# A change to a kernel

A Trainium2 kernel in raw Bass. Each change is traced through the code before it is run; then its result is given, and at the end why.

## The inputs

The reference program's inputs, by name, type and shape:

~~~text
x: float32 [6250, 128]
src: int32 [100000]
dst: int32 [100000]
edge_attr_4: float32 [100000, 4]
edge_attr_64: float32 [100000, 64]
edge_attr_8: float32 [100000, 8]
edge_weight: float32 [100000]
node_vec1: float32 [6250, 1]
L0_gnn_W: float32 [128, 128]
L0_gnn_gamma: float32 [128]
L0_gnn_beta: float32 [128]
L1_gnn_W_msg: float32 [128, 128]
L1_gnn_b_msg: float32 [128]
L1_gnn_W_upd: float32 [128, 128]
L1_gnn_b_upd: float32 [128]
L2_gnn_w1: float32 [320, 128]
L2_gnn_b1: float32 [128]
L2_gnn_w2: float32 [128, 128]
L2_gnn_b2: float32 [128]
L2_gnn_wg: float32 [320, 128]
L2_gnn_bg: float32 [128]
L2_gnn_wu: float32 [256, 128]
L2_gnn_bu: float32 [128]
L3_gnn_w_lin1_s: float32 [32, 32]
L3_gnn_w_lin1_v: float32 [32, 32]
L3_gnn_fc_w1: float32 [8, 64]
L3_gnn_fc_w2: float32 [64, 128]
L3_gnn_w_lin2_s: float32 [64, 32]
L3_gnn_w_lin2_v: float32 [64, 32]
~~~

## The kernel

This version passes the check below. Parts that the changes do not touch are left out, as marked.

~~~python
from contextlib import ExitStack
import concourse.bass as bass
from concourse import mybir
ALU = mybir.AluOpType
ACT = mybir.ActivationFunctionType
F32 = mybir.dt.float32
I32 = mybir.dt.int32
BF16 = mybir.dt.bfloat16
AX = mybir.AxisListType
P = 128
N = 6250
E = 100000
D = 128
NB = (N + P - 1) // P
NBT = NB + 1
ROWS = (E + P - 1) // P
EPAD = ROWS * P
RING = 16
GROUP = RING // 2
# ... lines 20 to 26 stand in the diff
EPS = 1e-5
MUL = 32
SILU_NORM = 1.6791767923989418
# ... lines 30 to 36 stand in the diff
    with ExitStack() as ctx:
        ctx.enter_context(nc.allow_non_contiguous_dma(reason="single columns and interleaved weights, once each"))
        def sb(name, shape, dt=F32):
            return ctx.enter_context(nc.sbuf_tensor(name, shape, dt))
        def sem(name):
            return ctx.enter_context(nc.semaphore(name))
        def dram(name, shape, dt=F32):
            return nc.dram_tensor(name, shape, dt, kind="Internal").ap()
        e_src, e_dst, e_w = dram("e_src", [EPAD, 1], I32), dram("e_dst", [EPAD, 1], I32), dram("e_w", [EPAD, 1])
        e_a4, e_a8, e_a64 = dram("e_a4", [EPAD, 4]), dram("e_a8", [EPAD, 8]), dram("e_a64", [EPAD, 64])
        blk_f, blk_i, bin_next = dram("blk_f", [E, 1]), dram("blk_i", [E, 1], I32), dram("bin_next", [64, 1])
        sums = [dram(f"sums{k}", [(NBT + 1) * P, 128]) for k in range(COPIES)]
        table = [None, dram("table1", [NBT * P, 128]),
                 dram("table2", [NBT * P, 256]), dram("table3", [NBT * P, 128])]
        X = sb("X", [P, NBT, D])
        big = sb("big", [P, BIGW])
        Tz = big[:, 0:NBT * 128].rearrange("p (b f) -> p b f", f=128)
        acc = [big[:, 0:NBT * 128].rearrange("p (b f) -> p b f", f=128),
               big[:, 0:NBT * 129].rearrange("p (b f) -> p b f", f=129),
               big[:, 0:NBT * 128].rearrange("p (b f) -> p b f", f=128),
               big[:, 0:NBT * L3W].rearrange("p (b f) -> p b f", f=L3W)]
        Qp = big[:, NBT * 128:NBT * 512].bitcast(BF16).rearrange("p (b f) -> p b f", f=768)
        src_it = sb("src_it", [P, META], I32)
        rel_it = sb("rel_it", [P, META])
        blk_row = sb("blk_row", [1, LEAD + META], I32)
        row_row = sb("row_row", [1, LEAD + META], I32)
        G = sb("G", [P, RING, 256])
        idx = sb("idx", [P, RING], I32)
        oh = sb("oh", [P, RING, 128])
        ident, ones, iota = sb("ident", [P, P]), sb("ones", [P, P]), sb("iota", [P, P])
# ... lines 67 to 71 left out
        deg, rdeg = sb("deg", [P, NBT]), sb("rdeg", [P, NBT])
# ... lines 73 to 79 stand in the diff
        WORK = 7040
        work = sb("work", [P, WORK])
        def view(at, shape):
            n = 1
            for d in shape:
                n *= d
            assert at + n <= WORK
            v = work[:, at:at + n]
            if len(shape) == 2:
                return v.rearrange("p (a b) -> p a b", b=shape[1])
            if len(shape) == 3:
                return v.rearrange("p (a b c) -> p a b c", b=shape[1], c=shape[2])
            return v
        pre_s, sg = view(0, [4, 256]), view(1024, [8, 256])
        sil, silT = view(3072, [4, 128]), view(3584, [4, 128])
        msg, ohT = view(4096, [4, L3W]), view(5376, [4, 128])
        aT, a12 = view(5888, [4, 128]), view(6400, [RING, 12])
        w_it, to_spare = view(5888, [META]), view(1024 + 2048, [META])
        gam, bet, bn = view(6784, [D]), view(6912, [D]), view(0, [4, D])
        pre2, sg2 = view(0, [4, 256]), view(1024, [2, 4, 256])
        sil2, silT2, msg2 = view(3072, [4, 128]), view(3584, [4, 128]), view(4096, [2, 4, 128])
        ohT2 = view(5120, [256]).bitcast(BF16).rearrange("p (a b) -> p a b", b=128)
# ... lines 102 to 107 stand in the diff
        same = msg[:, :, 0:P]
# ... lines 109 to 111 left out
        def setup(shape, dt=F32):
# ... lines 113 to 132 left out
        bank = [ctx.enter_context(nc.psum_tensor(f"bank{i}", [P, 512], F32)) for i in range(8)]
# ... lines 134 to 137 left out
        blk_count, blocks_ready, blocks_out = sem("blk_count"), sem("blocks_ready"), sem("blocks_out")
        small_copied, a64_copied, tail_ready = sem("small_copied"), sem("a64_copied"), sem("tail_ready")
        sort_in, sort_out = [sem(f"sort_in{k}") for k in range(2)], [sem(f"sort_out{k}") for k in range(2)]
        sort_base, sort_bin = sem("sort_base"), sem("sort_bin")
# ... lines 142 to 150 stand in the diff
        out_done = sem("out_done")
        def Phase(name, names):
            return {n: sem(f"{name}_{n}") for n in names.split()}
        scattered = [sem(f"scattered{k}") for k in range(COPIES)]
        zeroed, sums_in = sem("zeroed"), sem("sums_in")
        EDGE = [Phase("l0", "idx_ready oh_ready t_done ev_done row_done w_done same_ready dup_done spare_done sum_done out_ready"),
# ... lines 157 to 164 stand in the diff
                Phase("post2", "s a h_ready a_ready t_done tT_ready mm_done sig_done final"),
                Phase("post3", "a_ready t_done tT_ready mm_done final")]
        barrier_no = {}
        def barrier(eng):
# ... lines 169 to 171 left out
        def held(eng, s, value):
            eng.wait_ge(s, value)
            eng.sem_inc(gate, 1)
        def edge_steps(eng, depth, top, body):
            top(0)
            for k in range(RING):
                body(k, k, 0, lambda lag: k >= lag)
            with eng.Fori(RING, ITEMS, RING) as turn:
                top(turn)
                for k in range(RING):
                    body(turn + k, k, turn, lambda lag: True)
            top(ITEMS)
            for k in range(depth):
                body(ITEMS + k, k, ITEMS, lambda lag: k < lag)
        def dma_value(per_item, before, turn, k, lag):
            uses = (turn if per_item == 16 else turn * (per_item // 16))
# ... lines 188 to 201 stand in the diff
                    top(ITEMS + 4 * k)
                body(QUADS + k, k, lambda lag: k < lag)
# ... lines 204 to 210 stand in the diff
            with eng.Fori(2, NBT // 2) as pair:
# ... lines 212 to 215 left out
        def at(a, b):
            return a[:, bass.ds(b, 1), :].rearrange("p o f -> p (o f)")
# ... lines 218 to 222 left out
        loads = [(wraw[:, 0, :], W0), (wraw[:, 1, :], Wmsg), (wraw[:, 2, :], Wupd),
                 (WPQ[:, 0:128], w1[0:128, :]), (WPQ[:, 128:256], wg[0:128, :]),
                 (WPQ[:, 256:384], w1[128:256, :]), (WPQ[:, 384:512], wg[128:256, :]),
# ... lines 226 to 232 stand in the diff
                 (gam[:], gamma.partition_broadcast(P)), (bet[:], beta.partition_broadcast(P)),
# ... lines 234 to 243 left out
        def _(sp):
# ... lines 245 to 262 left out
            def store_table(layer, before):
                u, wid = NBT * layer, table[layer].shape[1]
                def body(b, s, live):
                    sp.wait_ge(pre["evac"], b + (1 + u))
                    sp.dma_start(table[layer][bass.ds(b * P, P), :], out_s[:, s, 0:wid]).then_inc(stored[s], 16)
                block_steps(sp, 0, body)
                for s in range(2):
                    sp.wait_ge(stored[s], before + 16 * (NBT // 2))
# ... lines 271 to 288 stand in the diff
                with sp.Fori(RING, ITEMS, RING) as turn:
                    top(turn)
                    for k in range(RING):
                        held(sp, freed, turn + (k - RING + 1))
                        load(k, turn)
            def load_edge_rows():
                ph = EDGE[2]
                regs = [sp.alloc_register(f"erow_{k}") for k in range(RING)]
                def top(item):
                    sp.load(regs, row_row[0:1, bass.ds(item + LEAD, RING)])
                def body(q, k, live):
                    if live(2):
                        held(sp, ph["t_done"], q - 1)
# ... lines 302 to 319 stand in the diff
                    sp.dma_start(out[0:(NB - 1) * P, :].rearrange("(b p) d -> p b d", p=P), X[:, 0:NB - 1, :]).then_inc(out_done, 16)
# ... lines 321 to 335 left out
        def _(pool):
# ... lines 337 to 449 left out
            for k in range(COPIES):
                pool.wait_ge(scattered[k], 16 * (ITEMS // COPIES + 1))
            barrier(pool)
# ... lines 453 to 473 stand in the diff
        def _(pe):
# ... lines 475 to 497 left out
            def node_tables(layer):
# ... lines 499 to 502 left out
                def body(b, s, live):
# ... lines 504 to 508 left out
                    if live(1):
# ... lines 510 to 515 left out
                        for c in range(0, n, 256):
                            to, w = bank[2 + c // 128 + o][:, 0:min(n, 256)], min(n - c, 256)
                            mm = t.matmul(to, tT[:, o, 0:P], Wt[:, c:c + w], start=True, stop=bias is None)
                            if bias is not None:
                                mm = t.matmul(to, ones_b[0:3, :], bias[:, c:c + w], start=False, stop=True)
# ... lines 521 to 537 stand in the diff
                regs = [pe.alloc_register(f"zblk{k}") for k in range(RING)]
                def top(turn):
                    pe.load(regs, blk_row[0:1, bass.ds(turn + (LEAD - 4), RING)])
# ... lines 541 to 563 left out
            def edges2():
                ph = EDGE[2]
                regs = [pe.alloc_register(f"qblk{k}") for k in range(RING)]
                def top(item):
                    pe.load(regs, blk_row[0:1, bass.ds(item + (LEAD - 4), RING)])
                def body(q, k, live):
# ... lines 570 to 611 left out
                    if live(3):
                        if live(3 + 2):
                            pe.wait_ge(ph["acc_done"], 4 * q - 16)
                        pe.wait_ge(ph["msg_done"], q - 2)
                        for j in range(4):
# ... lines 617 to 653 stand in the diff
                parts = {1: [(src_s, 0, P, WuT[:])],
# ... lines 655 to 680 left out
            def batch_sums():
                for which, of in enumerate((acc[0], big[:, NBT * 128:2 * NBT * 128].rearrange("p (b f) -> p b f", f=128))):
                    pe.wait_ge(POST[0]["s"], 2 + which)
                    for b in range(NB):
                        rows = P if b < NB - 1 else N - (NB - 1) * P
                        mm = t.matmul(bank[which][:, 0:P], ones[0:rows, :], of[0:rows, b, :], start=(b == 0), stop=(b == NB - 1))
                    mm.then_inc(POST[0]["z"], 1)
# ... lines 688 to 694 stand in the diff
                    node_updates(layer)
        @block.scalar
        def _(act):
# ... lines 698 to 704 left out
            def node_tables(layer):
# ... lines 706 to 711 left out
                def body(b, s, live):
                    if live(0):
                        normed(pre, b, s, live(2), pre["t_done"], u)
                    if live(2):
                        act.wait_ge(pre["mm_done"], b + (u - 1))
                        if layer == 0:
                            a.activation(at(Tz, b - 2), bank[2 + s][:, 0:P], ACT.Copy).then_inc(pre["evac"], 1)
                            return
                        if live(2 + 2) or layer > 1:
                            act.wait_ge(stored[s], 16 * (NBT // 2) * (layer - 1) + (b - 2 - s) * 8)
                        if layer == 2:
                            a.activation(Qp[:, bass.ds(b - 2, 1), 0:256].rearrange("p o f -> p (o f)"), bank[4 + s][:, 0:256],
                                         ACT.Copy).then_inc(q_hi, 1)
# ... lines 725 to 731 stand in the diff
                def body(n, k, turn, live):
                    if live(2):
                        s = (k - 2) % RING
                        act.wait_ge(ph["t_done"], n - 2 + 1)
                        if live(2 + 4):
                            act.wait_ge(ph["row_done"], n - 2 - 3)
                        a.activation(ohT[:, s % 4, :], bank[s % 2][:, 0:P], ACT.Copy).then_inc(ph["ev_done"], 1)
                    if live(4):
                        s = (k - 4) % RING
                        act.wait_ge(ph["row_done"], n - 4 + 1)
                        if live(4 + 4):
                            act.wait_ge(ph["sum_done"], n - 4 - 3)
                        a.activation(scaled[:, s % 4, :], bank[2 + s % 2][:, 0:P], ACT.Copy,
                                     scale=w_it[:, bass.ds(n - 4, 1)]).then_inc(ph["w_done"], 1)
                edge_steps(act, 4, lambda turn: None, body)
                barrier(act)
            def edges2():
                ph = EDGE[2]
                def body(q, k, live):
# ... lines 751 to 755 left out
                    if live(1):
# ... lines 757 to 759 left out
                        a.activation(sg2[:, (k - 1) % 2, :, :], pre2, ACT.Sigmoid).then_inc(ph["sig_done"], 1)
                    if live(0):
                        act.wait_ge(ph["t_done"], q + 1)
                        if live(1):
# ... lines 764 to 799 stand in the diff
                if layer == 2:
                    act.wait_ge(ph["a"], 1)
                def body(b, s, live):
                    if live(0):
                        if layer < 3:
                            normed(ph, b, s, live(2), ph["final"] if layer == 1 else ph["t_done"])
                        if live(2):
                            act.wait_ge(ph["t_done"], b - 1)
                        of = acc[layer][:, bass.ds(b, 1), 0:wid].rearrange("p o f -> p (o f)")
                        scale = rdeg[:, bass.ds(b, 1)] if layer == 2 else 1.0
                        a.activation(src_s[:, s, 0:wid], of, ACT.Copy, scale=scale).then_inc(ph["a_ready"], 1)
                    if live(1) and layer == 2:
                        act.wait_ge(ph["mm_done"], b)
                        if live(1 + 2):
                            act.wait_ge(ph["final"], b - 2)
                        a.activation(sg_s[:, 1 - s, :], bank[3 - s][:, 0:P], ACT.Sigmoid).then_inc(ph["sig_done"], 1)
                block_steps(act, 1, body)
# ... lines 817 to 823 stand in the diff
                    barrier(act)
# ... lines 825 to 827 left out
        def _(dve):
# ... lines 829 to 913 left out
            dve.wait_ge(meta_T, 1)
# ... lines 915 to 922 stand in the diff
            v.tensor_tensor(br_p[0:1, 2, :], br_r, br_p[0:1, 1, :], ALU.subtract).then_inc(bias_split, 1)
# ... lines 924 to 948 left out
            def node_tables(layer):
# ... lines 950 to 965 left out
                def body(b, s, live):
# ... lines 967 to 971 left out
                    if live(2) and layer == 2:
# ... lines 973 to 979 left out
                        dve.wait_ge(q_step, 3 * b - 4)
# ... lines 981 to 1016 stand in the diff
                link(v.tensor_scalar(to_spare[:], src_it[:], -1.0, iota_p[:, 0:1], ALU.mult, ALU.add))
# ... lines 1018 to 1024 stand in the diff
                        if live(1 + 4):
# ... lines 1026 to 1058 left out
            def edges2():
                ph = EDGE[2]
# ... lines 1061 to 1085 stand in the diff
                            last = v.tensor_tensor(pre2[:, j::2, :], bank[1 + j][:, :].rearrange("p (a f) -> p a f", f=256),
                                                   G[:, p + j:p + 4:2, :], ALU.add)
                        last.then_inc(ph["add_done"], 1)
# ... lines 1089 to 1092 left out
                    if live(2):
                        dve.wait_ge(ph["m_done"], q - 1)
                        if live(4):
                            dve.wait_ge(ph["agg_done"], q - 3)
                        v.tensor_tensor(msg2[:, k % 2, :, :], bank[5][:, :].rearrange("p (a f) -> p a f", f=P),
                                        sg2[:, k % 2, :, P:2 * P], ALU.mult).then_inc(ph["msg_done"], 1)
# ... lines 1099 to 1139 stand in the diff
                wid = {1: P, 2: 2 * P, 3: 3 * P}[layer]
# ... lines 1141 to 1174 left out
            def batch_norm():
# ... lines 1176 to 1200 left out
                v.scalar_tensor_tensor(out=X[0:rows, NB - 1, :], in0=z[0:rows, NB - 1, :], scalar=0.0,
                                       in1=X[0:rows, NB - 1, :], op0=ALU.max, op1=ALU.add)
# ... lines 1203 to 1209 stand in the diff
                    node_updates(layer)
# ... lines 1211 to 1226 left out
    for i, (shape, dtype) in enumerate(_OUTS):
# ... lines 1228 to 1232 left out
~~~

## The check

Each version is built for the chip and then run in the instruction-level simulator with its race detector on. The run must end, and the outputs must be finite and agree with the reference within bounds. A version can fail by a data race, a semaphore race, a deadlock, NaN or inf, wrong values, a read of memory that it has not written, or a refusal by the build. The simulator fills memory that was never written with NaN and refuses most reads of bytes that still belong to an earlier tile. The race detector takes semaphore waits and drains, with what follows from them, as order. Queue order serves between TensorE's matmuls and transposes, except in the row-tile case below; on another engine it does not order a compute instruction's write after an earlier compute instruction's read, whatever the distance. It also counts as data races, when nothing orders them, two engines on one PSUM bank and 32-partition quadrant, reads included; two matmuls from different row tiles of one tiling mode into one bank and quadrant; and two Pool instructions in which different Q7 cores both read or both write the same 16 partitions, the cores being counted from each operand's start partition. A wait on an engine's compute instruction covers its earlier compute instructions. Most reads of SBUF or PSUM bytes last written under another tensor's name are refused, padding included.

## Change 1, to the kernel above

~~~diff
--- before.py
+++ after.py
@@ -20,7 +20,7 @@
 CHUNKS = (ROWS + NB - 1 + P - 1) // P
 ITEMS = (ROWS + NB - 1 + RING - 1) // RING * RING
 META = CHUNKS * P
-LEAD = 16
+LEAD = 32
 NOWHERE = NBT * P + 512
 EP, EC = 125, E // 125
 COPIES = 4
@@ -30,7 +30,7 @@
 L3W = 320
 BIGW = NBT * 512
 QUADS = ITEMS // 4
-assert ITEMS <= META and EP * EC == E and NBT % 2 == 0
+assert ITEMS <= META and EP * EC == E and NBT % 2 == 0 and QUADS % 8 == 0
 def gnn_layers(nc, x, src, dst, edge_attr_4, edge_attr_64, edge_attr_8, edge_weight,
                W0, gamma, beta, Wmsg, bmsg, Wupd, bupd, w1, b1, w2, b2, wg, bg, wu, bu,
                wl1s, wl1v, fc1, fc2, wl2s, wl2v, out):
@@ -73,7 +73,6 @@
         W0T, WmT, WuT = sb("W0T", [P, P]), sb("WmT", [P, P]), sb("WuT", [P, P])
         WPQ, We2, w2s, wus = sb("WPQ", [P, 512]), sb("We2", [P, 256]), sb("w2s", [P, P]), sb("wus", [P, 2, P])
         Wl1, Wl2 = sb("Wl1", [P, P]), sb("Wl2", [P, 3, P])
-        fc1s, fc2s = sb("fc1s", [8, 64]), sb("fc2s", [64, 128])
         bias3 = sb("bias3", [3, 4 * P + 512], BF16)
         BR_MSG, BR_UPD, BR_B2, BR_BU, BR_Q = 0, P, 2 * P, 3 * P, 4 * P
         dup, spare = sb("dup", [P, RING]), sb("spare", [P, RING])
@@ -102,6 +101,13 @@
         eT2 = view(5376, [2, 128])
         a64 = view(5632, [8, 64])
         rq = view(6144, [2, 256])
+        spare3 = big[:, NBT * L3W:BIGW]
+        fc1q = spare3[0:32, 0:256].rearrange("p (a b) -> p a b", b=P)
+        fc2q = spare3[:, 256:512]
+        pr3 = spare3[:, 512:2560].rearrange("p (s j c t f) -> p s j c t f", s=2, j=4, c=2, t=4)
+        msg3 = spare3[:, 2560:7680].rearrange("p (s j f) -> p s j f", s=4, j=4)
+        aT3, hid3 = view(0, [2, 128]), view(256, [2, 256])
+        a8q, a4q = view(768, [8, 4, 8]), view(1024, [8, 4, 4])
         hs, src_s, sg_s, out_s = sil[:, 0:2, :], msg[:, 0:2, :], silT[:, 0:2, :], pre_s[:, 0:2, :]
         tT = sg[:, 0:4, :].rearrange("p (s q) f -> p s (q f)", s=2)
         src_b = G[:, :, 0:P].bitcast(I32)
@@ -142,9 +148,10 @@
         sort_rank, sort_pos, sort_go = sem("sort_rank"), sem("sort_pos"), sem("sort_go")
         meta_rows, meta_rel, meta_T, meta_out = sem("meta_rows"), sem("meta_rel"), sem("meta_T"), sem("meta_out")
         gate = sem("gate")
-        gathered = [sem(f"gathered{k}") for k in range(RING)]
         attr_in = [sem(f"attr_in{k}") for k in range(RING)]
-        gather2 = [sem(f"gather2_{k}") for k in range(4)]
+        quad_in = [[sem(f"quad_in{layer}_{k}") for k in range(4)] for layer in (1, 2, 3)]
+        attr3 = [sem(f"attr3_{k}") for k in range(8)]
+        fc_zero, fc_in, fc_ready = sem("fc_zero"), sem("fc_in"), sem("fc_ready")
         attr2 = [sem(f"attr2_{k}") for k in range(2)]
         bias_split, bias_in, q_hi, q_step = sem("bias_split"), sem("bias_in"), sem("q_hi"), sem("q_step")
         stored = [sem(f"stored{k}") for k in range(2)]
@@ -157,8 +164,8 @@
                 Phase("l1", "oh_ready agg_done acc_done"),
                 Phase("l2", "oh_ready t_done ev_done pre_done add_done sig_done sil_done "
                             "t2_done ev2_done m_done msg_done agg_done acc_done"),
-                Phase("l3", "oh_ready t_done ev_done h_done sig_done hid_done w_done "
-                            "prod_done msg_done agg_done acc_done")]
+                Phase("l3", "oh_ready t_done ev_done h_done hid_done w_done "
+                            "prod_done vec_done es_done agg_done acc_done")]
         pre = Phase("pre", "stat ln_ready rstd_ready h_ready t_done tT_ready mm_done evac")
         POST = [Phase("post0", "s z a"),
                 Phase("post1", "s h_ready a_ready t_done tT_ready mm_done final"),
@@ -188,14 +195,15 @@
             return uses + before + per_item * ((k - lag) // RING + 1)
         G_USES = 16 * (ITEMS // RING)
         A_BEFORE = {0: 0, 3: 16 * (ITEMS // RING)}
-        def quad_steps(eng, depth, top, body):
+        def quad_steps(eng, depth, top, body, turn):
             for k in range(8):
                 if k % 4 == 0:
                     top(4 * k)
                 body(k, k, lambda lag: k >= lag)
-            with eng.Fori(8, QUADS, 4) as q:
-                top(q * 4)
-                for k in range(4):
+            with eng.Fori(8, QUADS, turn) as q:
+                for k in range(turn):
+                    if k % 4 == 0:
+                        top(q * 4 + 4 * k)
                     body(q + k, k, lambda lag: True)
             for k in range(depth):
                 if k % 4 == 0:
@@ -204,7 +212,7 @@
         def landed(each, ring, q, k, lag):
             if isinstance(q, int):
                 return each * ((q - lag) // ring + 1)
-            return (q - k % 4) * (each // ring) + each * ((k % 4 - lag) // ring + 1)
+            return (q - k) * (each // ring) + each * ((k - lag) // ring + 1)
         def block_steps(eng, depth, body):
             for b in range(4):
                 body(b, b % 2, lambda lag: b >= lag)
@@ -226,7 +234,6 @@
                  (We2[0:64, 0:128], w1[256:320, :]), (We2[0:64, 128:256], wg[256:320, :]),
                  (We2[64:128, 0:128], w1[256:320, :]), (We2[64:128, 128:256], wg[256:320, :]),
                  (w2s[:], w2), (wus[:, 0, :], wu[0:128, :]), (wus[:, 1, :], wu[128:256, :]),
-                 (fc1s[:], fc1), (fc2s[:], fc2),
                  (br[:, BR_MSG:BR_MSG + P], row(bmsg)), (br[:, BR_UPD:BR_UPD + P], row(bupd)),
                  (br[:, BR_B2:BR_B2 + P], row(b2)), (br[:, BR_BU:BR_BU + P], row(bu)),
                  (br[:, BR_Q + 256:BR_Q + 384], row(b1)), (br[:, BR_Q + 384:BR_Q + 512], row(bg)),
@@ -271,18 +278,14 @@
                 barrier(sp)
             def load_attributes(layer):
                 ph = EDGE[layer]
-                freed = ph["dup_done"] if layer == 0 else ph["msg_done"]
+                freed = ph["dup_done"]
                 regs = [sp.alloc_register(f"row{layer}_{k}") for k in range(RING)]
                 def top(turn):
                     sp.load(regs, row_row[0:1, bass.ds(turn + LEAD, RING)])
                 def load(k, turn):
                     r = sp.snap(regs[k], min_val=0, max_val=ROWS - 1)
-                    if layer == 0:
-                        sp.dma_start(src_b[:, k, :], e_src[bass.ds(r * P, P), :].rearrange("e o -> (o e)").partition_broadcast(P)
-                                     ).then_inc(attr_in[k], 16)
-                    else:
-                        sp.dma_start(a12[:, k, 0:8], e_a8[bass.ds(r * P, P), :]).then_inc(attr_in[k], 16)
-                        sp.dma_start(a12[:, k, 8:12], e_a4[bass.ds(r * P, P), :]).then_inc(attr_in[k], 16)
+                    sp.dma_start(src_b[:, k, :], e_src[bass.ds(r * P, P), :].rearrange("e o -> (o e)").partition_broadcast(P)
+                                 ).then_inc(attr_in[k], 16)
                 top(0)
                 for k in range(RING):
                     load(k, 0)
@@ -302,18 +305,42 @@
                     for j in range(4):
                         r = sp.snap(regs[k % 4 * 4 + j], min_val=0, max_val=ROWS - 1)
                         sp.dma_start(a64[:, k % 2 * 4 + j, :], e_a64[bass.ds(r * P, P), :]).then_inc(attr2[k % 2], 16)
-                quad_steps(sp, 0, top, body)
+                quad_steps(sp, 0, top, body, 4)
+            def load_small_rows():
+                ph = EDGE[3]
+                regs = [sp.alloc_register(f"arow_{k}") for k in range(RING)]
+                def top(item):
+                    sp.load(regs, row_row[0:1, bass.ds(item + LEAD, RING)])
+                def body(q, k, live):
+                    if live(8):
+                        held(sp, ph["vec_done"], q - 7)
+                        held(sp, ph["es_done"], q - 7)
+                    for j in range(4):
+                        r = sp.snap(regs[k % 4 * 4 + j], min_val=0, max_val=ROWS - 1)
+                        sp.dma_start(a8q[:, k, j, :], e_a8[bass.ds(r * P, P), :]).then_inc(attr3[k], 16)
+                        sp.dma_start(a4q[:, k, j, :], e_a4[bass.ds(r * P, P), :]).then_inc(attr3[k], 16)
+                quad_steps(sp, 0, top, body, 8)
+            def load_fc():
+                sp.wait_ge(fc_zero, 1)
+                for j in range(4):
+                    sp.dma_start(fc1q[8 * j:8 * j + 8, j // 2, 64 * (j % 2):64 * (j % 2) + 64], fc1).then_inc(fc_in, 16)
+                for h in range(2):
+                    sp.dma_start(fc2q[64 * h:64 * h + 64, 128 * h:128 * h + 128], fc2).then_inc(fc_in, 16)
             for layer in range(4):
+                if layer == 3:
+                    load_fc()
                 if layer:
                     store_table(layer, 16 * (NBT // 2) * (layer - 1))
                 else:
                     barrier(sp)
                 if layer == 2:
                     sp.wait_ge(a64_copied, 48)
-                if layer == 2:
+                if layer == 0:
+                    load_attributes(layer)
+                elif layer == 2:
                     load_edge_rows()
-                elif layer != 1:
-                    load_attributes(layer)
+                elif layer == 3:
+                    load_small_rows()
                 barrier(sp)
                 if layer == 3:
                     barrier(sp)
@@ -453,21 +480,18 @@
             barrier(pool)
             for layer in range(1, 4):
                 wid = acc[layer].shape[2]
+                if layer == 3:
+                    g.memset(spare3[:, 0:512], 0.0).then_inc(fc_zero, 1)
                 g.memset(big[:, 0:NBT * wid], 0.0)
                 barrier(pool)
-                ph, tab, wid = EDGE[layer], table[layer], table[layer].shape[1]
+                tab, wid = table[layer], table[layer].shape[1]
+                freed = EDGE[layer][(None, "agg_done", "add_done", "prod_done")[layer]]
                 for n in range(ITEMS):
                     k = n % RING
-                    if layer == 2:
-                        if k % 4 == 0 and n >= RING:
-                            pool.wait_ge(ph["add_done"], n // 4 - 3)
-                        pool.indirect_dma_start(G[:, k, 0:wid], None, tab,
-                                                bass.IndirectOffsetOnAxis(ap=src_it[:, n:n + 1], axis=0)).then_inc(gather2[k // 4], 16)
-                        continue
-                    if n >= RING:
-                        pool.wait_ge(ph["agg_done" if layer == 1 else "prod_done"], n - RING + 1)
+                    if k % 4 == 0 and n >= RING:
+                        pool.wait_ge(freed, n // 4 - 3)
                     pool.indirect_dma_start(G[:, k, 0:wid], None, tab,
-                                            bass.IndirectOffsetOnAxis(ap=src_it[:, n:n + 1], axis=0)).then_inc(gathered[k], 16)
+                                            bass.IndirectOffsetOnAxis(ap=src_it[:, n:n + 1], axis=0)).then_inc(quad_in[layer - 1][k // 4], 16)
                 barrier(pool)
                 barrier(pool)
         @block.tensor
@@ -521,17 +545,20 @@
                         mm.then_inc(pre["mm_done"], 1)
                 block_steps(pe, 1, body)
                 barrier(pe)
-            def aggregate(layer):
-                ph, wid = EDGE[layer], acc[layer].shape[2]
-                def body(n, k, turn, live):
-                    if live(3):
-                        s = (k - 3) % RING
-                        pe.wait_ge(gathered[s], dma_value(16, 0, turn, k, 3))
-                        if live(3 + 4):
-                            pe.wait_ge(ph["acc_done"], n - 3 - 3)
-                        pe.wait_ge(ph["oh_ready"], n - 3 + 1)
-                        t.matmul(bank[s % 4][:, 0:wid], oh[:, s, :], G[:, s, 0:wid], start=True, stop=True).then_inc(ph["agg_done"], 1)
-                edge_steps(pe, 3, lambda turn: None, body)
+            def edges1():
+                ph, wid = EDGE[1], acc[1].shape[2]
+                def body(q, k, live):
+                    if live(1):
+                        o = (k - 1) % 2
+                        pe.wait_ge(quad_in[0][(k - 1) % 4], landed(64, 4, q, k, 1))
+                        if live(1 + 2):
+                            pe.wait_ge(ph["acc_done"], 4 * q - 8)
+                        pe.wait_ge(ph["oh_ready"], q)
+                        for j in range(4):
+                            n = (k - 1) % 4 * 4 + j
+                            mm = t.matmul(bank[4 * o + j][:, 0:wid], oh[:, n, :], G[:, n, 0:wid], start=True, stop=True)
+                        mm.then_inc(ph["agg_done"], 1)
+                quad_steps(pe, 1, lambda item: None, body, 4)
                 barrier(pe)
             def edges0():
                 ph = EDGE[0]
@@ -617,37 +644,42 @@
                             mm = t.matmul(bank[6 + (k - 3) % 2][:, j * P:(j + 1) * P], oh[:, (k - 3) % 4 * 4 + j, :],
                                           msg2[:, (k - 3) % 2, j, :], start=True, stop=True)
                         mm.then_inc(ph["agg_done"], 1)
-                quad_steps(pe, 3, top, body)
+                quad_steps(pe, 3, top, body, 4)
                 barrier(pe)
             def edges3():
                 ph = EDGE[3]
-                def body(n, k, turn, live):
+                pe.wait_ge(fc_ready, 1)
+                def body(q, k, live):
                     if live(1):
-                        s = (k - 1) % RING
-                        if live(1 + 2):
-                            pe.wait_ge(ph["ev_done"], n - 1 - 1)
-                        pe.wait_ge(attr_in[s], dma_value(32, A_BEFORE[3], turn, k, 1))
-                        t.transpose(bank[(0, 4)[s % 2]][0:8, 0:P], a12[:, s, 0:8], ident[:]).then_inc(ph["t_done"], 1)
-                    if live(3):
-                        s = (k - 3) % RING
-                        if live(3 + 2):
-                            pe.wait_ge(ph["hid_done"], n - 3 - 1)
-                        pe.wait_ge(ph["ev_done"], n - 3 + 1)
-                        t.matmul(bank[(1, 5)[s % 2]][0:64, 0:P], fc1s[:], aT[0:8, s % 4, :], start=True, stop=True).then_inc(ph["h_done"], 1)
-                    if live(5):
-                        s = (k - 5) % RING
-                        if live(5 + 2):
-                            pe.wait_ge(ph["prod_done"], n - 5 - 1)
-                        pe.wait_ge(ph["hid_done"], n - 5 + 1)
-                        t.matmul(bank[2 + s % 2][:, 0:P], silT[0:64, s % 4, :], fc2s[:], start=True, stop=True).then_inc(ph["w_done"], 1)
-                    if live(8):
-                        s = (k - 8) % RING
-                        if live(8 + 2):
-                            pe.wait_ge(ph["acc_done"], n - 8 - 1)
-                        pe.wait_ge(ph["oh_ready"], n - 8 + 1)
-                        pe.wait_ge(ph["msg_done"], n - 8 + 1)
-                        t.matmul(bank[6 + s % 2][:, 0:L3W], oh[:, s, :], msg[:, s % 4, :], start=True, stop=True).then_inc(ph["agg_done"], 1)
-                edge_steps(pe, 8, lambda turn: None, body)
+                        if live(2):
+                            pe.wait_ge(ph["hid_done"], q - 1)
+                        pe.wait_ge(ph["ev_done"], q)
+                        for h in range(2):
+                            mm = t.matmul(bank[1][:, h * P:(h + 1) * P], fc1q[:, h, :], aT3[0:32, (k - 1) % 2, :], start=True, stop=True)
+                        mm.then_inc(ph["h_done"], 1)
+                    if live(2):
+                        if live(4):
+                            pe.wait_ge(ph["prod_done"], q - 3)
+                        pe.wait_ge(ph["hid_done"], q - 1)
+                        for h in range(2):
+                            mm = t.matmul(bank[2 + k % 2][:, h * 256:(h + 1) * 256], hid3[:, k % 2, h * P:(h + 1) * P], fc2q[:, :],
+                                          start=True, stop=True)
+                        mm.then_inc(ph["w_done"], 1)
+                    if live(0):
+                        if live(1):
+                            pe.wait_ge(ph["ev_done"], q)
+                        pe.wait_ge(attr3[k % 8], landed(128, 8, q, k, 0))
+                        t.transpose(bank[0][0:32, 0:P], a8q[:, k % 8, :, :].rearrange("p a f -> p (a f)"), ident[:]).then_inc(ph["t_done"], 1)
+                    if live(4):
+                        pe.wait_ge(ph["oh_ready"], q - 3)
+                        pe.wait_ge(ph["vec_done"], q - 3)
+                        pe.wait_ge(ph["es_done"], q - 3)
+                        for j in range(4):
+                            if live(5):
+                                pe.wait_ge(ph["acc_done"], 4 * q - 19 + j)
+                            mm = t.matmul(bank[4 + j][:, 0:L3W], oh[:, k % 4 * 4 + j, :], msg3[:, k % 4, j, :], start=True, stop=True)
+                        mm.then_inc(ph["agg_done"], 1)
+                quad_steps(pe, 4, lambda item: None, body, 8)
                 barrier(pe)
             def node_updates(layer):
                 ph = POST[layer]
@@ -688,7 +720,7 @@
                 barrier(pe)
             for layer in range(4):
                 node_tables(layer)
-                [edges0, lambda: aggregate(1), edges2, edges3][layer]()
+                [edges0, edges1, edges2, edges3][layer]()
                 if layer == 0:
                     batch_sums()
                 else:
@@ -725,7 +757,7 @@
                         a.activation(out_s[:, s, 0:wid], bank[2 + s][:, 0:wid], func).then_inc(pre["evac"], 1)
                 block_steps(act, 2, body)
                 barrier(act)
-            def aggregate(layer):
+            def edges1():
                 barrier(act)
             def edges0():
                 ph = EDGE[0]
@@ -764,36 +796,33 @@
                             act.wait_ge(ph["pre_done"], q)
                         a.activation(ohT2.rearrange("p a b -> p (a b)"), bank[0][:, :], ACT.Copy)
                         a.activation(eT2.rearrange("p a b -> p (a b)"), bank[4][:, 0:256], ACT.Copy).then_inc(ph["ev_done"], 1)
-                quad_steps(act, 2, lambda item: None, body)
+                quad_steps(act, 2, lambda item: None, body, 4)
                 barrier(act)
             def edges3():
                 ph = EDGE[3]
-                def body(n, k, turn, live):
-                    if live(2):
-                        s = (k - 2) % RING
-                        act.wait_ge(ph["t_done"], n - 2 + 1)
-                        if live(2 + 4):
-                            act.wait_ge(ph["h_done"], n - 2 - 3)
-                        a.activation(aT[0:8, s % 4, :], bank[(0, 4)[s % 2]][0:8, 0:P], ACT.Copy).then_inc(ph["ev_done"], 1)
+                def body(q, k, live):
+                    if live(0):
+                        act.wait_ge(ph["t_done"], q + 1)
+                        if live(2):
+                            act.wait_ge(ph["h_done"], q - 1)
+                        a.activation(aT3[0:32, k % 2, :], bank[0][0:32, 0:P], ACT.Copy).then_inc(ph["ev_done"], 1)
+                    if live(1):
+                        act.wait_ge(ph["h_done"], q)
+                        if live(3):
+                            act.wait_ge(ph["w_done"], q - 2)
+                        a.activation(hid3[:, (k - 1) % 2, :], bank[1][:, 0:256], ACT.Silu, scale=float(8 ** -0.5)).then_inc(ph["hid_done"], 1)
                     if live(3):
-                        s = (k - 3) % RING
-                        act.wait_ge(ph["h_done"], n - 3 + 1)
-                        if live(3 + 4):
-                            act.wait_ge(ph["hid_done"], n - 3 - 3)
-                        a.activation(sg[0:64, s % 4, 0:P], bank[(1, 5)[s % 2]][0:64, 0:P], ACT.Sigmoid).then_inc(ph["sig_done"], 1)
-                    if live(7):
-                        s = (k - 7) % RING
-                        act.wait_ge(ph["prod_done"], n - 7 + 1)
-                        if live(7 + 4):
-                            act.wait_ge(ph["agg_done"], n - 7 - 3)
-                        pr = pre_s[:, s % 4, :]
-                        a.activation(msg[:, s % 4, 0:P], pr[:, 0:P], ACT.Copy, scale=a12[:, s, 8:9])
-                        for i in range(3):
-                            pair = pr[:, P:2 * P].rearrange("p (c f) -> p c f", f=MUL)[:, 0:i + 2:i + 1, :]
-                            to = msg[:, s % 4, P + 64 * i:P + 64 * i + 64].rearrange("p (c f) -> p c f", f=MUL)
-                            last = a.activation(to, pair, ACT.Copy, scale=a12[:, s, 9 + i:10 + i])
-                        last.then_inc(ph["msg_done"], 1)
-                edge_steps(act, 7, lambda turn: None, body)
+                        act.wait_ge(ph["prod_done"], q - 2)
+                        if live(7):
+                            act.wait_ge(ph["agg_done"], q - 6)
+                        o = k - 3
+                        for j in range(4):
+                            pr, to = pr3[:, o % 2, j, :, :, :], msg3[:, o % 4, j, :]
+                            a.activation(to[:, 0:P], pr[:, 0, :, :].rearrange("p t f -> p (t f)"), ACT.Copy, scale=a4q[:, o % 8, j, 0:1])
+                            last = a.activation(to[:, P:P + 64], pr[:, 1, 0:2, :].rearrange("p t f -> p (t f)"), ACT.Copy,
+                                                scale=a4q[:, o % 8, j, 1:2])
+                        last.then_inc(ph["es_done"], 1)
+                quad_steps(act, 3, lambda item: None, body, 8)
                 barrier(act)
             def node_updates(layer):
                 ph, wid = POST[layer], {1: P, 2: P, 3: L3W}[layer]
@@ -817,7 +846,7 @@
                 barrier(act)
             for layer in range(4):
                 node_tables(layer)
-                [edges0, lambda: aggregate(1), edges2, edges3][layer]()
+                [edges0, edges1, edges2, edges3][layer]()
                 if layer == 0:
                     act.wait_ge(POST[0]["s"], 4)
                     a.activation(bn[:, 2, :], bn[:, 1, :], ACT.Sqrt).then_inc(POST[0]["a"], 1)
@@ -915,8 +944,6 @@
             for k, w in enumerate((W0T, WmT, WuT)):
                 v.tensor_copy(w[:], bank[7][:, k * P:(k + 1) * P])
             v.tensor_scalar(Wl1[:], Wl1[:], float(MUL ** -0.5), None, ALU.mult)
-            v.tensor_scalar(fc1s[:], fc1s[:], float(8 ** -0.5), None, ALU.mult)
-            v.tensor_scalar(fc2s[:], fc2s[:], float(SILU_NORM / 8.0), None, ALU.mult)
             link(v.tensor_copy(br_p[0:1, 0, :], br))
             link(v.tensor_tensor(br_r, br, br_p[0:1, 0, :], ALU.subtract))
             link(v.tensor_copy(br_p[0:1, 1, :], br_r))
@@ -981,36 +1008,33 @@
                         v.tensor_tensor(piece(2), rq[:, s, :], piece(1), ALU.subtract).then_inc(q_step, 1)
                 block_steps(dve, 2 if layer == 2 else 1, body)
                 barrier(dve)
-            def onehot(ph, n, k, weighted, first, freed):
-                if not first:
-                    dve.wait_ge(freed, n - RING + 1)
-                if weighted:
-                    v.tensor_scalar(oh[:, k, :], iota[:], rel_it[:, bass.ds(n, 1)], w_it[:, bass.ds(n, 1)],
-                                    ALU.is_equal, ALU.mult).then_inc(ph["oh_ready"], 1)
-                else:
-                    v.tensor_scalar(oh[:, k, :], iota[:], rel_it[:, bass.ds(n, 1)], None,
-                                    ALU.is_equal).then_inc(ph["oh_ready"], 1)
-            def accumulate(layer, ph, n, lag, reg, ps):
-                b = dve.snap(reg, min_val=0, max_val=NB)
-                dve.wait_ge(ph["agg_done"], n - lag + 1)
-                if not (isinstance(n, int) and n == lag):
-                    dve.wait_ge(ph["acc_done"], n - lag)
-                to = at(acc[layer], b)
-                v.tensor_tensor(to, ps, to, ALU.add).then_inc(ph["acc_done"], 1)
+            def onehot4(ph, q, k):
+                v.tensor_tensor(oh[:, k % 4 * 4:k % 4 * 4 + 4, :], iota[:].unsqueeze(1).broadcast_to([P, 4, P]),
+                                rel_it[:, bass.ds(q * 4, 4)].unsqueeze(2).broadcast_to([P, 4, P]),
+                                ALU.is_equal).then_inc(ph["oh_ready"], 1)
             def block_regs(layer):
                 return [dve.alloc_register(f"ablk{layer}_{k}") for k in range(RING)]
-            def aggregate(layer):
-                ph, wid, LAG = EDGE[layer], acc[layer].shape[2], 4
-                regs = block_regs(layer)
-                def top(turn):
-                    dve.load(regs, blk_row[0:1, bass.ds(turn + (LEAD - LAG), RING)])
-                def body(n, k, turn, live):
+            def add_item(layer, reg, ps, before):
+                b = dve.snap(reg, min_val=0, max_val=NB)
+                to = at(acc[layer], b)
+                if before is not None:
+                    dve.wait_ge(EDGE[layer]["acc_done"], before)
+                v.tensor_tensor(to, ps, to, ALU.add).then_inc(EDGE[layer]["acc_done"], 1)
+            def edges1():
+                ph, wid = EDGE[1], acc[1].shape[2]
+                regs = block_regs(1)
+                def top(item):
+                    dve.load(regs, blk_row[0:1, bass.ds(item + (LEAD - 8), RING)])
+                def body(q, k, live):
                     if live(0):
-                        onehot(ph, n, k, layer == 0, isinstance(n, int), ph["agg_done"])
-                    if live(LAG):
-                        s = (k - LAG) % RING
-                        accumulate(layer, ph, n, LAG, regs[k], bank[s % 4][:, 0:wid])
-                edge_steps(dve, LAG, top, body)
+                        if live(4):
+                            dve.wait_ge(ph["agg_done"], q - 3)
+                        onehot4(ph, q, k)
+                    if live(2):
+                        dve.wait_ge(ph["agg_done"], q - 1)
+                        for j in range(4):
+                            add_item(1, regs[k % 4 * 4 + j], bank[k % 2 * 4 + j][:, 0:wid], 4 * q - 8 + j if live(3) or j else None)
+                quad_steps(dve, 2, top, body, 4)
                 barrier(dve)
             def edges0():
                 ph = EDGE[0]
@@ -1018,7 +1042,10 @@
                 link(v.tensor_scalar(to_spare[:], to_spare[:], float(NBT * P), None, ALU.add))
                 def body(n, k, turn, live):
                     if live(0):
-                        onehot(ph, n, k, False, isinstance(n, int), ph["t_done"])
+                        if live(RING):
+                            dve.wait_ge(ph["t_done"], n - RING + 1)
+                        v.tensor_scalar(oh[:, k, :], iota[:], rel_it[:, bass.ds(n, 1)], None,
+                                        ALU.is_equal).then_inc(ph["oh_ready"], 1)
                     if live(1):
                         s = (k - 1) % RING
                         dve.wait_ge(attr_in[s], dma_value(16, A_BEFORE[0], turn, k, 1))
@@ -1061,25 +1088,18 @@
                 regs = block_regs(2)
                 def top(item):
                     dve.load(regs, blk_row[0:1, bass.ds(item + (LEAD - 16), RING)])
-                def onehots(q, k):
-                    v.tensor_tensor(oh[:, k % 4 * 4:k % 4 * 4 + 4, :], iota[:].unsqueeze(1).broadcast_to([P, 4, P]),
-                                    rel_it[:, bass.ds(q * 4, 4)].unsqueeze(2).broadcast_to([P, 4, P]),
-                                    ALU.is_equal).then_inc(ph["oh_ready"], 1)
                 def body(q, k, live):
                     if live(4):
                         dve.wait_ge(ph["agg_done"], q - 3)
                         for j in range(4):
-                            b = dve.snap(regs[k % 4 * 4 + j], min_val=0, max_val=NB)
-                            to = at(acc[2], b)
-                            if live(5) or j:
-                                dve.wait_ge(ph["acc_done"], 4 * q - 16 + j)
-                            v.tensor_tensor(to, bank[6 + k % 2][:, j * P:(j + 1) * P], to, ALU.add).then_inc(ph["acc_done"], 1)
+                            add_item(2, regs[k % 4 * 4 + j], bank[6 + k % 2][:, j * P:(j + 1) * P],
+                                     4 * q - 16 + j if live(5) or j else None)
                     if isinstance(q, int) and q == 0:
-                        onehots(0, 0)
+                        onehot4(ph, 0, 0)
                     if live(1):
                         p = (k - 1) % 4 * 4
                         dve.wait_ge(ph["pre_done"], q)
-                        dve.wait_ge(gather2[(k - 1) % 4], landed(64, 4, q, k, 1))
+                        dve.wait_ge(quad_in[1][(k - 1) % 4], landed(64, 4, q, k, 1))
                         if live(2):
                             dve.wait_ge(ph["sil_done"], q - 1)
                         for j in range(2):
@@ -1099,41 +1119,53 @@
                     if live(0) and not (isinstance(q, int) and q == QUADS - 1):
                         if live(3):
                             dve.wait_ge(ph["agg_done"], q - 2)
-                        onehots(q + 1, k + 1)
-                quad_steps(dve, 4, top, body)
+                        onehot4(ph, q + 1, k + 1)
+                quad_steps(dve, 4, top, body, 4)
                 barrier(dve)
             def edges3():
-                ph, LAG = EDGE[3], 8
+                ph = EDGE[3]
                 regs = block_regs(3)
-                def top(turn):
-                    dve.load(regs, blk_row[0:1, bass.ds(turn + (LEAD - LAG), RING)])
-                def body(n, k, turn, live):
-                    if live(0):
-                        onehot(ph, n, k, False, isinstance(n, int), ph["agg_done"])
-                    if live(4):
-                        s = (k - 4) % RING
-                        dve.wait_ge(ph["sig_done"], n - 4 + 1)
-                        if live(4 + 4):
-                            dve.wait_ge(ph["w_done"], n - 4 - 3)
-                        v.tensor_tensor(silT[0:64, s % 4, :], bank[(1, 5)[s % 2]][0:64, 0:P], sg[0:64, s % 4, 0:P],
-                                        ALU.mult).then_inc(ph["hid_done"], 1)
-                    if live(6):
-                        s = (k - 6) % RING
-                        dve.wait_ge(ph["w_done"], n - 6 + 1)
-                        dve.wait_ge(gathered[s], dma_value(16, G_USES, turn, k, 6))
-                        if live(6 + 4):
-                            dve.wait_ge(ph["msg_done"], n - 6 - 3)
-                        to = pre_s[:, s % 4, :].rearrange("p (c i f) -> p c i f", c=2, f=MUL)
-                        w = bank[2 + s % 2][:, 0:P].rearrange("p (c f) -> p c f", f=MUL)
-                        v.tensor_tensor(to[:, :, 0, :], w[:, 0:2, :],
-                                        G[:, s, 0:MUL].unsqueeze(1).broadcast_to([P, 2, MUL]), ALU.mult)
-                        vecs = G[:, s, MUL:P].rearrange("p (i f) -> p i f", f=MUL).unsqueeze(1).broadcast_to([P, 2, 3, MUL])
-                        v.tensor_tensor(to[:, :, 1:4, :], w[:, 2:4, :].unsqueeze(2).broadcast_to([P, 2, 3, MUL]),
-                                        vecs, ALU.mult).then_inc(ph["prod_done"], 1)
-                    if live(LAG):
-                        s = (k - LAG) % RING
-                        accumulate(3, ph, n, LAG, regs[k], bank[6 + s % 2][:, 0:L3W])
-                edge_steps(dve, LAG, top, body)
+                v.tensor_scalar(fc2q, fc2q, float(SILU_NORM / 8.0), None, ALU.mult).then_inc(fc_ready, 1)
+                def top(item):
+                    dve.load(regs, blk_row[0:1, bass.ds(item + (LEAD - 20), RING)])
+                def body(q, k, live):
+                    def add(j):
+                        add_item(3, regs[k % 4 * 4 + j], bank[4 + j][:, 0:L3W], 4 * q - 20 + j if live(6) or j else None)
+                    o = k - 3
+                    pr = pr3[:, o % 2, :, :, :, :]
+                    w = bank[2 + o % 2][:, :].rearrange("p (j c f) -> p j c f", j=4, f=MUL)
+                    g4 = G[:, o % 4 * 4:o % 4 * 4 + 4, :]
+                    ev = a4q[:, o % 8, :, 2:4].unsqueeze(3).broadcast_to([P, 4, 2, MUL])
+                    to = msg3[:, o % 4, :, P:L3W].rearrange("p j (i t f) -> p j i t f", i=3, t=2)
+                    if live(5):
+                        dve.wait_ge(ph["agg_done"], q - 4)
+                        add(0)
+                    if live(3):
+                        dve.wait_ge(ph["w_done"], q - 2)
+                        dve.wait_ge(quad_in[2][o % 4], landed(64, 4, q, k, 3))
+                        if live(5):
+                            dve.wait_ge(ph["es_done"], q - 4)
+                        v.tensor_tensor(pr[:, :, :, 0, :], w[:, :, 0:2, :], g4[:, :, 0:MUL].unsqueeze(2).broadcast_to([P, 4, 2, MUL]), ALU.mult)
+                    if live(5):
+                        add(1)
+                    if live(3):
+                        vecs = g4[:, :, MUL:P].rearrange("p j (i f) -> p j i f", f=MUL)
+                        for c in range(2):
+                            last = v.tensor_tensor(pr[:, :, c, 1:4, :], w[:, :, 2 + c, :].unsqueeze(2).broadcast_to([P, 4, 3, MUL]),
+                                                   vecs, ALU.mult)
+                        last.then_inc(ph["prod_done"], 1)
+                    if live(5):
+                        add(2)
+                    if live(1):
+                        onehot4(ph, q - 1, k - 1)
+                    if live(3):
+                        dve.wait_ge(ph["prod_done"], q - 2)
+                        v.tensor_tensor(to[:, :, 1:3, 0, :], pr[:, :, 1, 0, :].unsqueeze(2).broadcast_to([P, 4, 2, MUL]), ev, ALU.mult)
+                    if live(5):
+                        add(3)
+                    if live(3):
+                        v.tensor_tensor(to[:, :, 1:3, 1, :], pr[:, :, 1, 2:4, :], ev, ALU.mult).then_inc(ph["vec_done"], 1)
+                quad_steps(dve, 5, top, body, 8)
                 barrier(dve)
             def node_updates(layer):
                 ph = POST[layer]
@@ -1203,7 +1235,7 @@
                 barrier(dve)
             for layer in range(4):
                 node_tables(layer)
-                [edges0, lambda: aggregate(1), edges2, edges3][layer]()
+                [edges0, edges1, edges2, edges3][layer]()
                 if layer == 0:
                     batch_norm()
                 else:
~~~

### Trace

1. The hunks in order.
 - Constants: LEAD goes from 16 to 32, and QUADS % 8 == 0 is asserted.
 - Buffers: `fc1s` and `fc2s` go. `spare3 = big[:, NBT*L3W:BIGW]` holds `fc1q`, `fc2q`, `pr3` and `msg3`; `aT3`, `hid3`, `a8q` and `a4q` sit in `work`.
 - Semaphores: `quad_in`, `attr3`, `fc_zero`, `fc_in`, `fc_ready`, `vec_done`, `es_done`.
 - Helpers: `quad_steps` gains `turn`, and `landed` uses `q - k`.
 - Loads: the fc1/fc2 start loads go. SP gains `load_small_rows` and `load_fc`.
 - Pool: a memset of `spare3[:, 0:512]`, then gathers counted per quad.
 - PE: `edges1` and `edges3` work by quads on banks 0 to 7.
 - ACT: `edges3` uses Silu and writes part of msg3.
 - DVE: the two setup scalings go; `onehot4`, `add_item`, `edges1` and a new `edges3` arrive.

2. Sizes. NB=49, NBT=50, ROWS=782, ITEMS=832, META=896, QUADS=208; 208 % 8 = 0. spare3 is columns 16000 to 25600, 9600 wide. pr3 takes 2·4·2·4·32 = 2048 (512:2560) and msg3 4·4·320 = 5120 (2560:7680). Both match. In `work`: aT3 0:256, hid3 256:768, a8q 768:1024, a4q 1024:1152, all disjoint.

3. Trips of `quad_steps`. With turn=8 the static part is quads 0..7, the loop runs 8..207, and the tail starts at 208. `landed(128, 8, q, k, 0)`: eight DMAs of 16 give 128; q=8, k=0 gives 8·16+128 = 256, the second use. `landed(64, 4, q, k, 3)` at q=8, k=0: 8·16 + 64·((-3)//4+1) = 128, and quad 5's slot 1 is then on its second use, 128. These agree. With turn=4, q - k equals the old q - k%4.

4. Register rows. DVE edges3 reads from item+12, a lag of 20 items, which is five quads. At the tail, tops at 832 and 848 read as far as 848+12+16 = 876, below 928. The code filling the lead entries is left out; the first top reads entries 12..27, and those below LEAD serve no live add.

5. Does the layer 1 quad form keep its banks apart? Quad q-1 goes to banks 4·((k-1)%2)+j. PE waits acc_done 4q-8, which is all of quad q-3, the bank's previous user. DVE's add of quad q-2 uses `bank[k % 2 * 4 + j]`, the same parity as k-2. Pool waits agg_done n//4-3: at n=16 that is 1, quad 0 read. Closed.

6. Weights in layer 3. Four copies of fc1 lie at rows 8j, half j//2, columns 64(j%2). The transpose gives rows 8j+c of aT3, so half h yields hidden rows for items 2h and 2h+1. fc2 lies in two diagonal blocks; output column h·256+(j%2)·128 = 128j. That matches the j-c-f view `w`. The zeros come from Pool's memset, after which `fc_zero` is raised.

7. Who orders the fc loads before their readers? SP: `sp.wait_ge(fc_zero, 1)`, then four DMAs into fc1q and two into fc2q, each `.then_inc(fc_in, 16)`, total 96. The first reader is DVE in edges3: `v.tensor_scalar(fc2q, fc2q, float(SILU_NORM / 8.0), ...).then_inc(fc_ready, 1)`, directly after `regs = block_regs(3)`. PE then waits only `fc_ready` ≥ 1 and reads both fc1q and fc2q. Searching the added lines, fc_in stands in its declaration and in the two increments, in no wait. As the name is new, no unchanged left-out line can wait on it.

8. Could something else order them? SP goes on to `store_table(3, ...)`, whose last lines wait for `stored[s]`, then `barrier(sp)`. The stored semaphores count other DMAs. The Trainium skill's page "DMA: Bandwidth & Descriptors" says completion is not FIFO per issuing engine, that nothing orders DMAs across the 16 engines, and that the completion semaphore is what an author has. Here the fc1 loads have 8 partitions, hence k of at most 8 engines, and the stores use others as well. The barrier's body is left out, but it passes through SP's instruction stream, and SP does not wait on fc_in. So fc2q's DMA write and DVE's read-write are unordered, and likewise fc1q's DMA write and PE's read. The old code loaded fc1s/fc2s in the common list, whose waits went with it.

9. Pool's memset of spare3 against layer 2's Qp readers in `big`: Pool passes the two end-of-layer barriers first, so the layer 2 edges and updates are past. Closed by `barrier(pool)` twice.

10. pr3 and msg3 reuse. DVE at q writes pr slot (q-3)%2, last used by quad q-5. `es_done` ≥ q-4 covers ACT's reads. DVE's own vec reads of quad q-5 are covered by `agg_done` ≥ q-4, as PE waited vec_done first. msg3's slot was last quad q-7's, also under agg_done. ACT waits agg_done q-6 before its part.

11. Rest of layer 3. PE waits acc_done 4q-19+j for bank 4+j: quad q-5's item j is count 4(q-5)+j+1. Exact. Step q of DVE needs w_done q-2 (PE step q-1) and es_done q-4 (ACT step q-2). PE needs vec_done q-3 (DVE step q-1). No cycle appears. a8q and a4q slots are freed by both vec_done and es_done q-7 for quad q-8. Closed.

12. Arithmetic in msg3: i=0 comes from ACT with a4 column 1, and i=1,2 from DVE with columns 2 and 3; pr columns c=1, t=0 and t=2,3 match the old strided pair. Silu(scale·x) equals the old product with sigmoid. The Trainium skill lists Silu among the functions; whether the simulator has it is not shown.

13. Weighing. The quad pipelines count correctly. The fault is the missing wait on `fc_in`: six DMAs into big are read by DVE and PE with no order. It is met at the entry of layer 3's edge phase, on any schedule as far as a race detector is concerned, before values could be compared. Forecast: a data race on fc2q, then fc1q.

Verdict before the run: it fails with a data race (chance of passing: 4 in 100).

### Result

The version failed with a semaphore race.

~~~text
SemaphoreRace: The program ends on core 0 but no engine of the core is ordered after these semaphore increments. Wait for each on core 0 before the program ends (a plain Pool drain also waits for Pool's own DMAs):
  semaphore $166 fc_in: SP (I-991) (incremented it to 16), SP (I-992) (incremented it to 32), SP (I-993) (incremented it to 48), 2 more, and last SP (I-996) (incremented it to 96)
~~~

## Trying a fix

Steps 7 and 8 found this fault. The message's fc_in, semaphore $166, rises to 96 through load_fc's six SP DMAs of 16 each. A repair can supply one wait for 96 before DVE scales fc2q; PE follows through fc_ready, so that place covers both readers.

~~~diff
--- before.py
+++ after.py
@@ -1126,4 +1126,5 @@
                 ph = EDGE[3]
                 regs = block_regs(3)
+                dve.wait_ge(fc_in, 96)
                 v.tensor_scalar(fc2q, fc2q, float(SILU_NORM / 8.0), None, ALU.mult).then_inc(fc_ready, 1)
                 def top(item):
~~~

The count 96 is reached only when all four fc1 copies and both fc2 blocks have landed, so DVE and, through fc_ready, PE are ordered after every DMA. No deadlock is added: SP issues the loads after fc_zero, which needs nothing from DVE's layer 3 edge phase. The recounted quad waits close, but left-out lines around blk_row and the barriers, or a second fault hidden so far, could still fail the run. Chance of passing: 78 in 100.

The patched version passed the check.

The run confirms that one wait for all six loads is enough for this check; the patched version was not run on a chip. It cures the fault and keeps the whole change. It gives up only that DVE could start the scaling without a wait for the loads' own semaphore. A wait for 96 at the end of `load_fc` would hold SP before `store_table`, and would reach DVE through a barrier whose body is left out.

## Why change 1 failed

The rule that decides comes from the message: some engine has to be ordered after every DMA's semaphore increment before the program ends. Before the change the fc loads stood in the common `loads` list, whose wait is likely in left-out lines.

Whether a chip would read wrong weights is open (not run). The Trainium skill's page "DMA: Bandwidth & Descriptors" also says that a DMA's semaphore increment lands only after every earlier write from that SDMA engine. SP issues the stores of `store_table` after the six loads and waits for their full counts before its barrier. If these stores post from every engine that the loads use, their counts may cover the loads as well, and the barrier, whose body is left out, may carry that to DVE and PE. The wait on `fc_in` makes the order explicit and does not rest on this.

The trace in hindsight. Steps 7 and 8 reached the missing wait; step 13 chose the wrong class. It ends "Forecast: a data race on fc2q, then fc1q" and assumed that the unordered bytes would be reported first. Step 7 had found increments of `fc_in` and no wait, but never asked whether that is itself a fault, although the check lists a semaphore race as a failure of its own. Why no data race was reported first, the message does not explain.

Step 8 also says of the old common list that its "waits went with it". The diff removes only the two list entries, `(fc1s[:], fc1), (fc2s[:], fc2)`, and shows no removed wait. What was lost is membership in the list.

Step 8 also concludes too much in calling the data unordered. The case that its page gives against a later count is a later DMA on fewer engines than the earlier one; here the step itself has the stores use the loads' engines and others as well. The message reports only the increments and does not confirm a data race.

The other counts stand on recount: 832 items, 208 quads, 9600 spare columns, and the `acc_done` and `landed` values. In the patched version the data is ordered in the printed lines too, since DVE waits before it scales and PE waits for `fc_ready`.

To carry over. When loads move out of a shared list onto a new semaphore, find the wait for its full count (here 6 × 16 = 96). Before the first reader it orders the data as well; for this check some engine must in any case be ordered after every DMA's increment before the program ends. DMA increments that no engine is ordered after are reported as a semaphore race by themselves, whether or not the data is ordered in another way.
